# Moving the expert-tile loads from the sync queue to the scalar engine's queue, and flattening the sync engine's weight prefetch

A Trainium2 kernel in raw Bass, reviewed for correctness before it was run.

## The reference

~~~python
import numpy as np
import jax
import jax.numpy as jnp
def _softmax(x, axis=-1):
    return jax.nn.softmax(x, axis=axis)
def _gelu(x):
    return jax.nn.gelu(x, approximate=True)
def _silu(x):
    return jax.nn.silu(x)
def _sigmoid(x):
    return jax.nn.sigmoid(x)
def _layernorm(x, axis=-1, eps=1e-05):
    m = jnp.mean(x, axis=axis, keepdims=True)
    v = jnp.var(x, axis=axis, keepdims=True)
    return (x - m) / jnp.sqrt(v + eps)
def _scatter_add(tgt, idx, src, axis=0):
    return tgt.at[idx].add(src)
def _segment_sum(src, seg, n):
    return jax.ops.segment_sum(src, seg, n)
kernel_name = 'mk_flamingo_gated_d1_seqx_r4_484079'
def setup_inputs(seed: int=0):
    np.random.seed(seed)
    _w = jnp.asarray
    def _rec_inputs():
        import jax
        import jax.numpy as jnp
        _rk = jax.random.key(seed)
        x = -0.0002928 + 1 * jax.random.normal(jax.random.fold_in(_rk, 1), (16, 112, 256), jnp.float32)
        _lenS = 112 - jax.random.randint(jax.random.fold_in(_rk, 7), (16,), 0, max(1, 112 // 4) + 1, jnp.int32)
        _lenS2 = 375 - jax.random.randint(jax.random.fold_in(_rk, 8), (16,), 0, max(1, 375 // 4) + 1, jnp.int32)
        _ctx_1024P = jax.random.normal(jax.random.fold_in(_rk, 11), (16, 16, 256), jnp.float32)
        _ctx_1024c = jax.random.dirichlet(jax.random.fold_in(_rk, 511), 0.3 * jnp.ones((16,), jnp.float32), (16, 375))
        _ctx_1024t = jnp.einsum('bsk,bkd->bsd', _ctx_1024c, _ctx_1024P)
        _ctx_1024t = _ctx_1024t * jax.lax.rsqrt(jnp.mean(jnp.square(_ctx_1024t)) + 1e-12) * 0.953939
        ctx_1024 = -1.39393e-06 + 0.999914 * (_ctx_1024t + 0.3 * jax.random.normal(jax.random.fold_in(_rk, 611), (16, 375, 256), jnp.float32))
        fside_BxSxS2_0 = jax.random.uniform(jax.random.fold_in(_rk, 12), (16, 112, 375), jnp.float32, 0.0, 1)
        _validS = jnp.arange(112)[None, :] < _lenS[:, None]
        _validS2 = jnp.arange(375)[None, :] < _lenS2[:, None]
        _causal = jnp.tril(jnp.ones((112, 112), dtype=bool))
        mask_BxSxS2_ik1 = jnp.where(jnp.broadcast_to(_validS2[:, None, :], (16, 112, 375)), 1, 0).astype(jnp.int32)
        _g = jax.random.normal(jax.random.fold_in(_rk, 9001), (2, 1), jnp.float32)
        _g = jnp.sign(_g) * jnp.maximum(jnp.abs(_g), 1.0) + (_g == 0) * 1.0
        g_xattn = _g[0]
        g_ffn = _g[1]
        return (x, ctx_1024, fside_BxSxS2_0, mask_BxSxS2_ik1, g_xattn, g_ffn)
    x, ctx_1024, fside_BxSxS2_0, mask_BxSxS2_ik1, g_xattn, g_ffn = _rec_inputs()
    def _L0_xattn_setup():
        import jax, jax.numpy as jnp
        import numpy as np
        NUM_HEADS = 16
        HIDDEN = 256
        B, S = (2, 512)
        def _split_heads(x, H):
            b, s, d = x.shape
            return x.reshape(b, s, H, d // H).transpose(0, 2, 1, 3)
        key = jax.random.key(seed)
        ks = jax.random.split(key, 14)
        D = HIDDEN
        scale = 1.0 / np.sqrt(D)
        inp = {'query': jax.random.normal(ks[0], (B, S, D), jnp.float32), 'key_in': jax.random.normal(ks[1], (B, S, D), jnp.float32), 'value': jax.random.normal(ks[2], (B, S, D), jnp.float32), 'group_prob': jax.random.uniform(ks[3], (B, S, S), jnp.float32), 'mask': jax.random.randint(ks[4], (B, S, S), 0, 2, jnp.int32), 'wq_k': jax.random.normal(ks[5], (D, D), jnp.float32) * scale, 'wq_b': jnp.zeros((D,), jnp.float32), 'wk_k': jax.random.normal(ks[6], (D, D), jnp.float32) * scale, 'wk_b': jnp.zeros((D,), jnp.float32), 'wv_k': jax.random.normal(ks[7], (D, D), jnp.float32) * scale, 'wv_b': jnp.zeros((D,), jnp.float32), 'wo_k': jax.random.normal(ks[8], (D, D), jnp.float32) * scale, 'wo_b': jnp.zeros((D,), jnp.float32)}
        return inp
    _L0_xattn_all = _L0_xattn_setup()
    _L0_xattn_in = {k: v for k, v in _L0_xattn_all.items() if k in ('wq_k', 'wq_b', 'wk_k', 'wk_b', 'wv_k', 'wv_b', 'wo_k', 'wo_b')}
    del _L0_xattn_all
    def _L0_ffn_setup():
        import jax, jax.numpy as jnp
        import numpy as np
        D, H, O, E, TOPK = (256, 1024, 256, 8, 2)
        B, S = (4, 256)
        key = jax.random.key(seed)
        ks = jax.random.split(key, 12)
        std = 0.02
        return {'hidden_states': jax.random.normal(ks[0], (B, S, D), dtype=jnp.float32), 'norm_weight': jnp.ones((D,), dtype=jnp.float32), 'router_w': jax.random.normal(ks[1], (E, D), dtype=jnp.float32) * std, 'sw1': jax.random.normal(ks[2], (D, H), dtype=jnp.float32) * (1.0 / np.sqrt(D)), 'sb1': jnp.zeros((H,), dtype=jnp.float32), 'sw2': jax.random.normal(ks[3], (H, O), dtype=jnp.float32) * (1.0 / np.sqrt(H)), 'sb2': jnp.zeros((O,), dtype=jnp.float32), 'ew1': jax.random.normal(ks[4], (E, D, H), dtype=jnp.float32) * (1.0 / np.sqrt(D)), 'eb1': jnp.zeros((E, H), dtype=jnp.float32), 'ew2': jax.random.normal(ks[5], (E, H, O), dtype=jnp.float32) * (1.0 / np.sqrt(H)), 'eb2': jnp.zeros((E, O), dtype=jnp.float32)}
    _L0_ffn_all = _L0_ffn_setup()
    _L0_ffn_in = {k: v for k, v in _L0_ffn_all.items() if k in ('norm_weight', 'router_w', 'sw1', 'sb1', 'sw2', 'sb2', 'ew1', 'eb1', 'ew2', 'eb2')}
    del _L0_ffn_all
    return {'x': x, 'ctx_1024': ctx_1024, 'fside_BxSxS2_0': fside_BxSxS2_0, 'mask_BxSxS2_ik1': mask_BxSxS2_ik1, 'g_xattn': g_xattn, 'g_ffn': g_ffn, 'L0_xattn_wq_k': _L0_xattn_in['wq_k'], 'L0_xattn_wq_b': _L0_xattn_in['wq_b'], 'L0_xattn_wk_k': _L0_xattn_in['wk_k'], 'L0_xattn_wk_b': _L0_xattn_in['wk_b'], 'L0_xattn_wv_k': _L0_xattn_in['wv_k'], 'L0_xattn_wv_b': _L0_xattn_in['wv_b'], 'L0_xattn_wo_k': _L0_xattn_in['wo_k'], 'L0_xattn_wo_b': _L0_xattn_in['wo_b'], 'L0_ffn_norm_weight': _L0_ffn_in['norm_weight'], 'L0_ffn_router_w': _L0_ffn_in['router_w'], 'L0_ffn_sw1': _L0_ffn_in['sw1'], 'L0_ffn_sb1': _L0_ffn_in['sb1'], 'L0_ffn_sw2': _L0_ffn_in['sw2'], 'L0_ffn_sb2': _L0_ffn_in['sb2'], 'L0_ffn_ew1': _L0_ffn_in['ew1'], 'L0_ffn_eb1': _L0_ffn_in['eb1'], 'L0_ffn_ew2': _L0_ffn_in['ew2'], 'L0_ffn_eb2': _L0_ffn_in['eb2']}
def reference(x, ctx_1024, fside_BxSxS2_0, mask_BxSxS2_ik1, g_xattn, g_ffn, L0_xattn_wq_k, L0_xattn_wq_b, L0_xattn_wk_k, L0_xattn_wk_b, L0_xattn_wv_k, L0_xattn_wv_b, L0_xattn_wo_k, L0_xattn_wo_b, L0_ffn_norm_weight, L0_ffn_router_w, L0_ffn_sw1, L0_ffn_sb1, L0_ffn_sw2, L0_ffn_sb2, L0_ffn_ew1, L0_ffn_eb1, L0_ffn_ew2, L0_ffn_eb2):
    import jax
    import jax.numpy as jnp
    def _L0_xattn_ref(query, key_in, value, group_prob, mask, wq_k, wq_b, wk_k, wk_b, wv_k, wv_b, wo_k, wo_b):
        import jax, jax.numpy as jnp
        import numpy as np
        NUM_HEADS = 16
        HIDDEN = 256
        B, S = (2, 512)
        def _split_heads(x, H):
            b, s, d = x.shape
            return x.reshape(b, s, H, d // H).transpose(0, 2, 1, 3)
        H = NUM_HEADS
        dh = query.shape[-1] // H
        q = _split_heads(query @ wq_k + wq_b, H)
        k = _split_heads(key_in @ wk_k + wk_b, H)
        v = _split_heads(value @ wv_k + wv_b, H)
        logits = jnp.einsum('bhqd,bhkd->bhqk', q, k) / jnp.sqrt(jnp.asarray(dh, q.dtype))
        neg = (1.0 - mask.astype(q.dtype)) * -1000000000.0
        logits = logits + neg[:, None, :, :]
        attn = jax.nn.softmax(logits, axis=-1)
        attn = attn * group_prob[:, None, :, :]
        out = jnp.einsum('bhqk,bhkd->bhqd', attn, v)
        out = out.transpose(0, 2, 1, 3).reshape(query.shape[0], -1, H * dh)
        return out @ wo_k + wo_b
    def _L0_ffn_ref(hidden_states, norm_weight, router_w, sw1, sb1, sw2, sb2, ew1, eb1, ew2, eb2):
        import jax, jax.numpy as jnp
        import numpy as np
        D, H, O, E, TOPK = (256, 1024, 256, 8, 2)
        B, S = (4, 256)
        b, s, d = hidden_states.shape
        var = jnp.mean(jnp.square(hidden_states), axis=-1, keepdims=True)
        normed = hidden_states * jax.lax.rsqrt(var + 1e-08) * norm_weight
        shared = jnp.maximum(normed @ sw1 + sb1, 0.0) @ sw2 + sb2
        flat = normed.reshape(-1, d)
        T = flat.shape[0]
        probs = jax.nn.sigmoid(flat @ router_w.T)
        scores, idx = jax.lax.top_k(probs, TOPK)
        w = scores / (jnp.sum(scores, axis=-1, keepdims=True) + 1e-06)
        comb = jnp.zeros((T, E), dtype=flat.dtype)
        comb = comb.at[jnp.arange(T)[:, None], idx].add(w)
        h = jnp.maximum(jnp.einsum('td,edh->teh', flat, ew1) + eb1[None, :, :], 0.0)
        eo = jnp.einsum('teh,eho->teo', h, ew2) + eb2[None, :, :]
        routed = jnp.einsum('teo,te->to', eo, comb)
        return shared + routed.reshape(b, s, -1)
    x = x + jnp.tanh(g_xattn[0]) * _L0_xattn_ref(_layernorm(x, axis=-1), ctx_1024, ctx_1024, fside_BxSxS2_0, mask_BxSxS2_ik1, L0_xattn_wq_k, L0_xattn_wq_b, L0_xattn_wk_k, L0_xattn_wk_b, L0_xattn_wv_k, L0_xattn_wv_b, L0_xattn_wo_k, L0_xattn_wo_b)
    x = x + jnp.tanh(g_ffn[0]) * _L0_ffn_ref(_layernorm(x, axis=-1), L0_ffn_norm_weight, L0_ffn_router_w, L0_ffn_sw1, L0_ffn_sb1, L0_ffn_sw2, L0_ffn_sb2, L0_ffn_ew1, L0_ffn_eb1, L0_ffn_ew2, L0_ffn_eb2)
    return x
_drawn_inputs = setup_inputs
def setup_inputs(seed=0):
    import zlib
    import numpy as np
    out = dict(_drawn_inputs(seed))
    spreads = {'L0_xattn_wq_b': (0.0, 0.1),
     'L0_xattn_wk_b': (0.0, 0.1),
     'L0_xattn_wv_b': (0.0, 0.1),
     'L0_xattn_wo_b': (0.0, 0.1),
     'L0_ffn_norm_weight': (1.0, 0.2),
     'L0_ffn_sb1': (0.0, 0.1),
     'L0_ffn_sb2': (0.0, 0.1),
     'L0_ffn_eb1': (0.0, 0.1),
     'L0_ffn_eb2': (0.0, 0.1)}
    factors = {}
    for name, (base, spread) in spreads.items():
        noise = np.random.default_rng([zlib.crc32(name.encode()), seed]).standard_normal(out[name].shape)
        drawn = base * np.exp(spread * noise) if base else spread * noise
        out[name] = jnp.asarray(drawn.astype(out[name].dtype))
    for name, factor in factors.items():
        out[name] = (out[name] * factor).astype(out[name].dtype)
    return out
~~~

## The kernel before

This version passed the check below.

Parts that the change does not touch are left out, as marked.

~~~python
from contextlib import ExitStack
import concourse.bass as bass
from concourse import mybir
F32, F16, I32 = mybir.dt.float32, mybir.dt.float16, mybir.dt.int32
ALU = mybir.AluOpType
ACT = mybir.ActivationFunctionType
AX = mybir.AxisListType
P = 128
B, S, D = 16, 112, 256
S2, H = 375, 16
DH = D // H
T = B * S
NT = T // P
NTP = 8
KC = 3
KP = S2 // KC
ND = D // P
E, F = 8, 1024
NF = F // P
TILE = 256
ST = T // TILE
RT = (2 * T + E * (TILE - 1)) // TILE
ZT = -(-(RT + 2) // (B - 2))
ROWS = ZT * (B - 2) * TILE
assert ROWS >= (RT + 2) * TILE
RW = 2 * D + 4
YPAD = 4
YROWS = YPAD + 2 * T
SMALLS = 9
ZEROS = B - 2
QB = 4
QC = B // QB
Q_TILES = [range(-(-c * QB * S // P), -(-(c + 1) * QB * S // P)) for c in range(QC)]
W_ORDER = (1, 0, 2, 3)
HI, LO = 0, 1
PASSES = ((HI, HI), (HI, LO), (LO, HI))
ORDER = [h + d for h in range(0, H, 4) for d in (0, 2, 1, 3)]
SLOT = 64
STACK = 3 * DH
Q_PARTS, K_PARTS = (HI, LO, HI), (HI, HI, LO)
BACK = 2
LN_EPS, RMS_EPS = 1e-5, 1e-8
BIG = 3.0e38
def flamingo_block(nc, x, ctx, gp, mask, g_xattn, g_ffn, wq, bq, wk, bk, wv, bv, wo, bo, nw, router,
# ... lines 45 to 47 left out
    k_scratch = nc.dram_tensor("k_scratch", (B, H, STACK, S2), F16, kind="Internal").ap()
    q_scratch = nc.dram_tensor("q_scratch", (H, STACK, T), F16, kind="Internal").ap()
    x_sent = nc.dram_tensor("x_sent", (ROWS, RW), F16, kind="Internal").ap()
    y_back = nc.dram_tensor("y_back", (YROWS, D), F32, kind="Internal").ap()
    with ExitStack() as st:
        def sb(name, shape, dt):
            return st.enter_context(nc.sbuf_tensor(name, shape, dt))
        def sem(name):
            return st.enter_context(nc.semaphore(name))
# ... lines 57 to 65 left out
        q_stack = arena[:, :].bitcast(F16).rearrange("p (j t) -> p j t", j=H // 2)
        hid32 = arena[:, 0:NF * TILE].rearrange("p (f n) -> p f n", f=NF)
        hid = arena[:, NF * TILE:2 * NF * TILE].bitcast(F16).rearrange("p (a f n) -> p a f n", a=2, f=NF)
        back = arena[:, 0:NT * 2 * D].rearrange("p (i c d) -> p i c d", i=NT, c=2)
        xn2 = arena[:, 0:NT * D].rearrange("p (i d) -> p i d", i=NT)
# ... lines 71 to 115 left out
        est_i = sb("est_i", [P, 2, E], I32)
        tile_of = sb("tile_of", [P, E + 2], I32)
        token_row = sb("token_row", [P, NT], I32)
        words = sb("words", [P, TILE // P, 2], F32)
        dest = sb("dest", [P, TILE // P], I32)
        slots = sb("slots", [P, 2, NT], I32)
        w1s = sb("w1s", [P, ND, F], F32)
# ... lines 123 to 127 left out
        PAD = 2 * DH
# ... lines 129 to 131 left out
        NX = 2 * ND * F // 2 // D
        xin = sb("xin", [P, TILE // P, RW], F16)
        xT = sb("xT", [P, 2 * ND, TILE], F16)
        y_sb = sb("y_sb", [P, TILE // P, D], F32)
        zero = y_sb[:, :, :].rearrange("p a d -> p (a d)").bitcast(F16)
        ps = st.enter_context(nc.psum_tensor("ps", [P, 8, 512], F32))
        SC, PT, OB, PR = (0, 1), (2, 3), (4, 5), (6, 7)
        in_x, in_w = [sem(f"in_x{n}") for n in range(2)], [sem(f"in_wa{n}") for n in range(4)]
        in_small, in_bias = sem("in_small"), sem("in_bias")
        in_ctx = [sem(f"in_ctx{p}") for p in range(2)]
        in_mask = [sem(f"in_mask{p}") for p in range(2)]
        in_gp = [sem(f"in_gp{p}") for p in range(2)]
        consts = sem("consts")
        dve_step, act_step = sem("dve_step"), sem("act_step")
        dve_ask, act_ask, act_gave = sem("dve_ask"), sem("act_ask"), sem("act_gave")
# ... lines 147 to 165 left out
        gap_zero, pad_zero, sent_zero, sum_zero = sem("gap_zero"), sem("pad_zero"), sem("sent_zero"), sem("sum_zero")
        cnt_made, rank_mm, slot_made, tiles_made, scattered = (
            sem("cnt_made"), sem("rank_mm"), sem("slot_made"), sem("tiles_made"), sem("scattered"))
        in_w1, in_w2 = sem("in_w1"), sem("in_w2")
        in_b2 = sem("in_b2")
        w1_hi, w1_lo, w2_hi, w2_lo = sem("w1_hi"), sem("w1_lo"), sem("w2_hi"), sem("w2_lo")
        x_in = sem("x_in")
        xT_mm, xT_made = sem("xT_mm"), sem("xT_made")
        h_mm, h_relu, h_hi, h_split = sem("h_mm"), sem("h_relu"), sem("h_hi"), sem("h_split")
        y_mm, y_made, y_out, y_free = sem("y_mm"), sem("y_made"), sem("y_out"), sem("y_free")
        words_taken, word_made, dest_cmp = sem("words_taken"), sem("word_made"), sem("dest_cmp")
        back_in = [sem(f"back_in{n}") for n in range(NT // BACK)]
        mixed, out_done = sem("mixed"), sem("out_done")
        block = st.enter_context(nc.Block())
        SC_FREE, PROBS_FREE, PT_FREE, AT_FREE, O_FREE, Y_FREE = 2, 4, 2, 2, 2, 1
# ... lines 181 to 187 left out
        def _(sp):
            half = NT // 2
            w_of = (wq, wk, wv, wo)
            def load_x(n):
                rows = slice(n * half * P, (n + 1) * half * P)
                sp.dma_start(x_sb[:, n * half:(n + 1) * half], x_rows[rows].rearrange("(i p) d -> p i d", p=P)).then_inc(in_x[n], 16)
            def load_attention_weights(n):
                sp.dma_start(wstage[:, n], w_of[n].rearrange("(c p) n -> p c n", p=P)).then_inc(in_w[n], 16)
            def load_context(b, p):
                sp.dma_start(ctx_in[:, p], ctx[bass.ds(b, 1)].rearrange("a (c p) d -> p (a c) d", p=KP)).then_inc(in_ctx[p], 16)
            def load_sides(b, p):
                sp.dma_start(mask_in[:, p], mask[bass.ds(b, 1)].rearrange("a q k -> q (a k)")).then_inc(in_mask[p], 16)
                sp.dma_start(gp_in[:, p], gp[bass.ds(b, 1)].rearrange("a q k -> q (a k)")).then_inc(in_gp[p], 16)
            load_x(0)
            load_context(0, 0)
# ... lines 203 to 222 left out
            def restack_keys(b, p):
                for m in range(ND):
                    high, low = sp.compute_val(7 * b + 3 + m), sp.compute_val(2 * b + 1 + m)
                    sp.wait_ge(in_x[0], 16)
                    sp.wait_ge(prep_act, high)
                    sp.wait_ge(prep_lo, low)
                    heads = k_scratch[bass.ds(b, 1), m * H // ND:(m + 1) * H // ND].rearrange("a h r k -> (a h) r k")
                    for n, c in enumerate(K_PARTS):
                        sp.dma_start(heads[:, n * DH:(n + 1) * DH], kT[:, c, m]).then_inc(k_out, 16)
                    sp.wait_ge(k_out, 96 * b + 48 * m + 48)
                    for par in range(2):
                        lo, pairs = par * SLOT, slice(m * H // 2 // ND, (m + 1) * H // 2 // ND)
                        sp.dma_start(kst[lo:lo + STACK, p, pairs], heads.rearrange("(j e) r k -> e r j k", e=2)[par]
                                     ).then_inc(k_in[p][m], 16)
            def load_weights(e):
                if e > 0:
                    sp.wait_ge(w1_lo, e + 1)
# ... lines 240 to 247 left out
                sp.wait_ge(q_hi, ND * (c + 1))
                sp.wait_ge(q_lo, ND * (c + 1))
                for m in range(ND):
                    for n, a in enumerate(Q_PARTS):
                        sp.dma_start(q_scratch[m * H // ND:(m + 1) * H // ND, n * DH:(n + 1) * DH, cols], qT[:, a, m, cols]).then_inc(q_out, 16)
                sp.wait_ge(q_out, 96 * (c + 1))
                for par in range(2):
                    sp.dma_start(q_stack[par * SLOT:par * SLOT + STACK, :, cols],
                                 q_scratch[:, :, cols].rearrange("(j e) r t -> e r j t", e=2)[par]).then_inc(q_in[c], 16)
            restack_queries(0)
            sp.wait_ge(sent_zero, 1)
            def send_zeros(t):
                sp.dma_start(x_sent[bass.ds(t * ZT * TILE, ZT * TILE)].rearrange("(a p) c -> p a c", p=P),
                             zero[:, 0:RW].unsqueeze(1).to_broadcast([P, ZT * TILE // P, RW])).then_inc(z_done, 16)
            def step(t, p, more):
                if more:
                    turned, next_t = sp.compute_val(7 * t + 5), sp.compute_val(t + 1)
                    sp.wait_ge(in_x[0], 16)
                    sp.wait_ge(prep_mm, turned)
                    sp.wait_ge(ctx_lo, next_t)
                    sp.wait_ge(neg_made, next_t)
                    load_context(t + 2, p)
                    load_sides(t + 2, p)
                restack_keys(t + 1, 1 - p)
                if isinstance(t, int) and t + 1 < QC:
                    restack_queries(t + 1)
                if isinstance(t, int) and t + 1 == QC:
                    sp.wait_ge(small_T, 2)
                    sp.dma_start(w1s[:, :, :], sw1.rearrange("(c p) f -> p c f", p=P)).then_inc(in_w1, 16)
                    sp.wait_ge(w_lo, 4)
                    sp.dma_start(w2s[:, :, :], sw2.rearrange("(c p) d -> p c d", p=P)).then_inc(in_w2, 16)
                if more:
                    send_zeros(t)
            for t in range(QC + 1):
                step(t, t % 2, True)
            with sp.Fori(QC // 2, B // 2 - 2) as i:
                step(2 * i + 1, 1, True)
                step(2 * i + 2, 0, True)
            step(B - 3, 1, True)
            step(B - 2, 0, False)
            sp.wait_ge(w1_lo, 1)
            sp.wait_ge(w2_lo, 1)
            load_weights(0)
            sp.wait_ge(av_made, H // 2 * B + AT_FREE)
            sp.dma_start(b2_bc, eb2.partition_broadcast(P)).then_inc(in_b2, 16)
            def load_tile(r):
                sp.dma_start(xin[:, :, :], x_sent[bass.ds(r * TILE, TILE)].rearrange("(a p) c -> p a c", p=P)).then_inc(x_in, 16)
            load_weights(1)
            sp.wait_ge(scattered, 16 * 2 * NT)
            load_tile(0)
            sp.wait_ge(xT_mm, 1)
            sp.wait_ge(words_taken, 1)
            load_tile(1)
            sp.wait_ge(tiles_made, 1)
            for e in range(E):
                first = sp.value_load(tile_of[0:1, e:e + 1], min_val=e, max_val=RT)
                end = sp.value_load(tile_of[0:1, e + 1:e + 2], min_val=e + 1, max_val=RT)
                if e + 2 < E:
                    load_weights(e + 2)
                with sp.Fori(first, end) as r:
                    taken = sp.compute_val(r + 2)
                    sp.wait_ge(in_x[0], 16)
                    sp.wait_ge(xT_mm, taken)
                    sp.wait_ge(words_taken, taken)
                    load_tile(r + 2)
            done = sp.compute_val(end + Y_FREE)
            sp.wait_ge(in_x[0], 16)
            sp.wait_ge(y_free, done)
            for n in range(NT // BACK):
                sp.dma_start(back[:, n * BACK:(n + 1) * BACK].rearrange("p i c d -> p i (c d)"),
                             y_back[YPAD + n * BACK * 2 * P:YPAD + (n + 1) * BACK * 2 * P].rearrange("(i p c) d -> p i (c d)", p=P, c=2)
                             ).then_inc(back_in[n], 16)
            for n in range(NT // BACK):
                sp.wait_ge(mixed, (n + 1) * BACK)
                rows, tiles = slice(n * BACK * P, (n + 1) * BACK * P), slice(n * BACK, (n + 1) * BACK)
                sp.dma_start(out_rows[rows].rearrange("(i p) d -> p i d", p=P), x_sb[:, tiles]).then_inc(out_done, 16)
            sp.wait_ge(out_done, 16 * NT // BACK)
        @block.gpsimd
        def _(pool):
            pool.memset(ident[:, :], 0.0).then_inc(consts, 1)
            pool.wait_ge(consts, 1)
            pool.affine_select(out=ident[:, :], in_=ident[:, :], compare_op=ALU.not_equal, fill=1.0,
                               base=0, pattern=[[-1, P]], channel_multiplier=1).then_inc(consts, 1)
            pool.wait_ge(consts, 2)
            pool.tensor_copy(ident16[:, :], ident[:, :]).then_inc(consts, 1)
            pool.memset(ones16[:, :], 1.0).then_inc(consts, 1)
            pool.wait_ge(consts, 4)
            pool.memset(arena[32:64, :], 0.0).then_inc(gap_zero, 1)
            pool.wait_ge(gap_zero, 1)
            def make_neg(b, p, n):
                loaded = pool.compute_val(16 * n)
                pool.wait_ge(consts, 4)
                pool.wait_ge(in_mask[p], loaded)
                pool.tensor_scalar(neg[:, p], mask_in[:, p], 1.0e9, -1.0e9, ALU.mult, ALU.add).then_inc(neg_made, 1)
            def take_queries(b, p):
                rows = slice(0, SLOT + STACK)
                pool.tensor_copy(qb[rows, p], q_stack[rows, :, bass.ds(b * S, S)]).then_inc(qb_made, 1)
            def split_context(b, p, n, turned):
                loaded = pool.compute_val(16 * n)
                now = pool.compute_val(b + 1)
                pool.wait_ge(consts, 4)
                pool.wait_ge(in_ctx[p], loaded)
                if turned is not None:
                    pool.wait_ge(prep_mm, turned)
                pool.tensor_copy(ctx_pair[:, HI], ctx_in[:, p]).then_inc(ctx_hi, 1)
                pool.wait_ge(consts, 4)
                pool.wait_ge(ctx_hi, now)
                pool.tensor_tensor(ctx_pair[:, LO], ctx_in[:, p], ctx_pair[:, HI], ALU.subtract).then_inc(ctx_lo, 1)
            split_context(0, 0, 1, None)
            make_neg(0, 0, 1)
# ... lines 358 to 365 left out
            take_queries(1, 1)
            pool.memset(tri[:, :], 0.0).then_inc(consts, 1)
            pool.wait_ge(consts, 5)
            pool.affine_select(out=tri[:, :], in_=tri[:, :], compare_op=ALU.is_ge, fill=1.0,
                               base=0, pattern=[[-1, P]], channel_multiplier=1).then_inc(consts, 1)
            for e in range(E):
                pool.memset(order[:, e:e + 1], float(E - e)).then_inc(sum_zero, 1)
# ... lines 373 to 376 left out
            def step(t, p, n):
                turned = pool.compute_val(7 * t + 9)
                split_context(t + 2, p, n, turned)
                done = pool.compute_val(16 * t + 16 + SC_FREE)
                pool.wait_ge(consts, 4)
                pool.wait_ge(sc_read, done)
                make_neg(t + 2, p, n)
# ... lines 384 to 388 left out
            for c in range(2, QC):
                pool.wait_ge(q_in[c], 32)
            with pool.Fori(2, B // 2 - 1) as i:
                step(2 * i, 0, i + 2)
                step(2 * i + 1, 1, i + 2)
# ... lines 394 to 412 left out
            for i in range(NT):
                for j in range(2):
                    pool.indirect_dma_start(x_sent[:, :], bass.IndirectOffsetOnAxis(ap=slots[:, j, i:i + 1], axis=0),
                                            xpair[:, i], None).then_inc(scattered, 16)
            pool.wait_ge(tiles_made, 1)
            for e in range(E):
                first = pool.value_load(tile_of[0:1, e:e + 1], min_val=e, max_val=RT)
                end = pool.value_load(tile_of[0:1, e + 1:e + 2], min_val=e + 1, max_val=RT)
                if e + 1 < E:
                    split_low(e + 2, e % 2)
                with pool.Fori(first, end) as r:
                    made, gone = pool.compute_val(2 * r + 2 * ST + 4), pool.compute_val(32 * r + 32)
                    pool.wait_ge(consts, 4)
                    pool.wait_ge(y_made, made)
                    for a in range(TILE // P):
                        pool.indirect_dma_start(y_back[:, :], bass.IndirectOffsetOnAxis(ap=dest[:, a:a + 1], axis=0),
                                                y_sb[:, a], None).then_inc(y_out, 16)
                    pool.wait_ge(consts, 4)
                    pool.wait_ge(y_out, gone)
                    pool.sem_inc(y_free, 1)
        @block.scalar
        def _(act):
# ... lines 435 to 447 left out
            def prep_piece(b, k, p):
# ... lines 449 to 464 left out
                else:
                    act.activation(head_columns(p, 2, 3), bank(PR[0], KP, D).rearrange("p (c h d) -> p c h d", c=1, h=H),
                                   ACT.Copy).then_inc(prep_act, 1)
            def head_columns(p, first, end):
                return values_pad[p][:, first:end, 0:H * PAD].rearrange("p c (h e) -> p c h e", h=H)[:, :, :, DH:PAD]
            def take_sums(t, p):
                act.wait_ge(rT_mm, t + 1)
                act.wait_ge(o_read, t + O_FREE)
                act.activation(rT[:, :, :], turned_sums(p), ACT.Copy).then_inc(rT_made, 1)
            def split_out(t):
                act.wait_ge(o_read, t + 1 + O_FREE)
                act.activation(oT[:, HI, :, bass.ds(t * S, S)], o32[:, :, :], ACT.Copy).then_inc(oT_hi, 1)
            weights_high(W_ORDER[0])
            act.wait_ge(small_T, 1)
# ... lines 479 to 501 left out
            act.activation(gates[:, :], gates[:, :], ACT.Tanh).then_inc(act_gave, 1)
            def step(t, p, first=False, prep=True):
                act.wait_ge(rr_made, t + 1)
                pieces = {2: 0, 3: 1, 6: 2, 8: 3, 11: 4, 14: 5}
                for n in range(H):
                    act.wait_ge(sc_read, 16 * t + n + 1 + SC_FREE)
                    act.activation(probs[:, n % 4], probs[:, n % 4], ACT.Exp, bias=negmax[:, p, n:n + 1], scale=-1.0,
                                   accum_out=rowsum[:, p, ORDER[n]:ORDER[n] + 1]).then_inc(exp_made, 1)
                    if n == 0 and not first:
                        prep_piece(t, 6, p)
                    if prep and n in pieces:
                        prep_piece(t + 1, pieces[n], 1 - p)
                    if n == 5 and not first:
                        take_sums(t - 1, 1 - p)
                    if n == 8 and not first:
                        split_out(t - 1)
            step(0, 0, first=True)
            with act.Fori(0, B // 2 - 1) as i:
                step(2 * i + 1, 1)
                step(2 * i + 2, 0)
            step(B - 1, 1, prep=False)
            take_sums(B - 1, 1)
            split_out(B - 1)
            act.wait_ge(dve_ask, 2)
            act.activation(nrm[:, 1], nrm[:, 0], ACT.Sqrt).then_inc(act_gave, 1)
            def turned(i):
                act.wait_ge(n2_T, i + 1)
                act.activation(x2T[:, :, :, i * P:(i + 1) * P].rearrange("p a c t -> p (a c) t"),
                               ps[:, i % 4, 0:D].bitcast(F16).rearrange("p (c t) -> p c t", t=P), ACT.Copy).then_inc(n2_Ts, 1)
            act.wait_ge(root_made, 1)
            for i in range(NT):
                act.wait_ge(n2_made, i + 1)
                act.activation(xpair[:, i, 0:D], xn2[:, i], ACT.Copy, scale=nrm[:, 2, i:i + 1]).then_inc(n2_hi, 1)
                if i >= 2:
                    turned(i - 2)
            turned(NT - 2)
            turned(NT - 1)
            def split_high(n, p):
                act.wait_ge(in_w1, 16 * n + 16)
                act.activation(w1[:, p, HI], w1s[:, :, :], ACT.Copy).then_inc(w1_hi, 1)
            def activate(i, e):
                for f in range(NF):
                    act.wait_ge(h_mm, NF * i + (f | 1) + 1)
                    act.activation(hid32[:, f], ps[:, f // 2 % 4, f % 2 * TILE:(f % 2 + 1) * TILE], ACT.Relu,
                                   bias=b1[:, f, e:e + 1]).then_inc(h_relu, 1)
            def take_tile(r):
                act.wait_ge(xT_mm, r + 1)
                act.activation(xT[:, :, :], ps[:, 6, 0:2 * TILE].bitcast(F16).rearrange("p (c t) -> p c t", c=2 * ND),
                               ACT.Copy).then_inc(xT_made, 1)
            activate(0, E)
            split_high(1, 1)
            with act.Fori(1, ST) as i:
                activate(i, E)
            take_tile(0)
            act.wait_ge(dve_ask, 3)
            act.activation(top[:, 6:8], top[:, 6:8], ACT.Exp, scale=-1.0).then_inc(act_gave, 1)
            act.wait_ge(tiles_made, 1)
            for e in range(E):
                first = act.value_load(tile_of[0:1, e:e + 1], min_val=e, max_val=RT)
                end = act.value_load(tile_of[0:1, e + 1:e + 2], min_val=e + 1, max_val=RT)
                if e + 1 < E:
                    split_high(e + 2, e % 2)
                with act.Fori(first, end) as r:
                    activate(r + ST, e)
                    take_tile(r + 1)
        @block.tensor
        def _(pe):
            pe.wait_ge(consts, 3)
            pe.wait_ge(in_bias, 32)
            pe.transpose(bank(PR[0], P, 4), bcol_in[:, :], ident[0:4, 0:4]).then_inc(small_T, 1)
            def turn_x(tiles):
                for i in tiles:
                    pe.wait_ge(xn_made, i + 1)
                    if i >= 4:
                        pe.wait_ge(xn_lo, i - 3)
                    for c in range(ND):
                        mm = pe.transpose(ps[:, i % 4, c * P:(c + 1) * P], xn[:, i % NX, c * P:(c + 1) * P], ident[:, :])
                    mm.then_inc(xn_T, 1)
            def queries(c):
                pe.wait_ge(w_lo, 2)
                pe.wait_ge(xn_hi, Q_TILES[c].stop)
                pe.wait_ge(xn_lo, Q_TILES[c].stop)
                for m in range(ND):
                    if c > 0:
                        pe.wait_ge(q_lo, ND * (c - 1) + m + 1)
                    parts = [(w, a, k) for k in range(ND) for w, a in PASSES]
                    for j, (w, a, k) in enumerate(parts):
                        mm = pe.matmul(bank(OB[m], P, QB * S), wpair[:, 0, w, k, m * P:(m + 1) * P],
                                       xnT[:, a, k, c * QB * S:(c + 1) * QB * S], start=(j == 0), stop=(j == len(parts) - 1))
                    mm.then_inc(q_mm, 1)
            def turn_ctx(b, k):
                if k == 0:
                    pe.wait_ge(ctx_lo, b + 1)
                    if isinstance(b, int) and b == 0:
                        pe.wait_ge(small_out, 2)
                    else:
                        pe.wait_ge(prep_act, 7 * b)
                for a in range(2):
                    for c in range(KC):
                        mm = pe.transpose(turned_ctx(k)[:, a, c, 0:KP], ctx_pair[:, a, c, k * P:(k + 1) * P], ident16[0:KP, 0:KP])
                mm.then_inc(prep_mm, 1)
            def keys(b, m, part):
                if part == 0:
                    pe.wait_ge(prep_act, 7 * b + 2)
                    if isinstance(b, int) and b == 0 and m == 0:
                        pe.wait_ge(w_lo, 1)
                for j, (w, a) in enumerate(PASSES):
                    mm = pe.matmul(bank(PR[m], P, S2), wpair[:, 1, w, part, m * P:(m + 1) * P], ctxT[:, a, part],
                                   start=(part == 0 and j == 0), stop=(part == 1 and j == 2))
                if part == 1:
                    mm.then_inc(prep_mm, 1)
# ... lines 613 to 618 left out
            def vals(b, c, part):
                if c == 0 and part == 0:
                    pe.wait_ge(prep_lo, 2 * b + 2)
                    if isinstance(b, int) and b == 0:
                        pe.wait_ge(w_lo, 5)
                        pe.wait_ge(consts, 4)
                if c == 2 and part == 0:
                    pe.wait_ge(prep_act, 7 * b + 5)
# ... lines 627 to 664 left out
            def values(t, n, p):
# ... lines 666 to 669 left out
                for c in range(KC):
                    for k in (n, n + 1):
                        h = ORDER[k]
                        half, row = h // (H // ND), h % (H // ND) // 2 * PAD
                        first = h * PAD + (DH if h % 2 == 0 else 0)
                        mm = pe.matmul(ps[row:row + PAD, OB[p], half * S:(half + 1) * S], values_pad[p][:, c, first:first + PAD],
                                       probsT[:, k % 4, c], start=(h % 2 == 0 and c == 0), stop=(h % 2 == 1 and c == KC - 1))
                mm.then_inc(av_made, 1)
# ... lines 678 to 696 left out
            for n in range(4):
                scores(0, n, 0, 32)
            def step(t, p, loads, loaded, loaded_next, first=False, prep=True):
                for n in range(H):
                    turn_probs(t, n)
# ... lines 702 to 705 left out
                    if n % 2 == 0:
                        if n > 0:
                            values(t, n - 2, p)
                        elif not first:
                            values(t - 1, H - 2, 1 - p)
                    if n == 3 and not first:
                        turn_sums(t - 1, 1 - p)
                    if prep:
                        prep_slot(t + 1, n, 1 - p, loads)
            pe.wait_ge(small_out, 4)
            pe.wait_ge(w_lo, 6)
            step(0, 0, 1, 32, 32, first=True)
            with pe.Fori(0, B // 2 - 1) as i:
                step(2 * i + 1, 1, i + 2, i * 32 + 32, i * 32 + 64)
                step(2 * i + 2, 0, i + 2, i * 32 + 64, i * 32 + 64)
# ... lines 721 to 752 left out
            def turn_tile(r):
                pe.wait_ge(x_in, 16 * r + 16)
                for a in range(TILE // P):
                    for c in range(2 * ND):
                        mm = pe.transpose(ps[:, 6, 0:2 * TILE].bitcast(F16)[:, c * TILE + a * P:c * TILE + (a + 1) * P],
                                          xin[:, a, c * P:(c + 1) * P], ident16[:, :])
                mm.then_inc(xT_mm, 1)
            def hidden(p, rows):
                for f in range(NF):
                    parts = [(w, a, k) for k in range(ND) for w, a in PASSES]
                    for j, (w, a, k) in enumerate(parts):
                        mm = pe.matmul(ps[:, f // 2 % 4, f % 2 * TILE:(f % 2 + 1) * TILE], w1[:, p, w, k, f * P:(f + 1) * P],
                                       rows(a, k), start=(j == 0), stop=(j == len(parts) - 1))
                    mm.then_inc(h_mm, 1)
            def results(i, p):
                for a in range(TILE // P):
                    pe.wait_ge(y_made, 2 * i + a + 1)
                    for f in range(NF):
# ... lines 771 to 776 left out
            def shared_tile(i):
                hidden(0, lambda a, k: x2T[:, a, k, bass.ds(i * TILE, TILE)])
                if isinstance(i, int) and i == 0:
                    rank_pairs()
# ... lines 781 to 783 left out
            def rank_pairs():
                pe.wait_ge(consts, 6)
                pe.wait_ge(cnt_made, 1)
                rk = bank(PR[1], P, NT * E)
# ... lines 788 to 792 left out
            shared_tile(0)
            with pe.Fori(1, ST - 1) as i:
                shared_tile(i)
            shared_tile(ST - 1)
            pe.wait_ge(tiles_made, 1)
            for e in range(E):
                first = pe.value_load(tile_of[0:1, e:e + 1], min_val=e, max_val=RT)
                end = pe.value_load(tile_of[0:1, e + 1:e + 2], min_val=e + 1, max_val=RT)
                p = (e + 1) % 2
                pe.wait_ge(w1_lo, e + 2)
                pe.wait_ge(w2_lo, e + 2)
                with pe.Fori(first, end) as r:
                    pe.wait_ge(xT_made, r + 1)
                    hidden(p, lambda a, k: xT[:, a * ND + k])
# ... lines 807 to 809 left out
        def _(dve):
# ... lines 811 to 822 left out
            for i in range(NT):
                if i % (NT // 2) == 0:
                    dve.wait_ge(in_x[i // (NT // 2)], 16)
                last = dve.bn_stats(stats[:, i], x_sb[:, i])
            then(last)
# ... lines 828 to 887 left out
            def mask_scores(t, n, p):
                if n == 0:
                    dve.wait_ge(neg_made, t + 1)
                head = dve.compute_val(16 * t + n + 1)
                dve.wait_ge(neg_made, 1)
                dve.wait_ge(sc_made, head)
# ... lines 894 to 913 left out
            def split_out(t):
                dve.wait_ge(oT_hi, t + 1)
                cols = bass.ds(t * S, S)
                dve.tensor_tensor(oT[:, LO, :, cols], o32[:, :, :], oT[:, HI, :, cols], ALU.subtract).then_inc(oT_lo, 1)
            for n in range(3):
                mask_scores(0, n, 0)
            def step(t, p, first=False, prep=True):
                for n in range(H):
                    if n + 3 < H:
# ... lines 923 to 926 left out
                    if prep and n in (5, 7):
                        keys_low(t + 1, (n - 5) // 2)
                    if n == 1 and not first:
                        invert_sums(t - 1, 1 - p)
                    if n == 6 and not first:
                        divide(t - 1, 1 - p)
                    if n == 9 and not first:
                        split_out(t - 1)
            step(0, 0, first=True)
            with dve.Fori(0, B // 2 - 1) as i:
                step(2 * i + 1, 1)
                step(2 * i + 2, 0)
# ... lines 939 to 992 left out
            def place_pairs():
                dve.wait_ge(rank_mm, 2)
                then(dve.tensor_scalar(est_i[:, 0, :], ps[:, PR[1], NT * E:(NT + 1) * E], 1.0, float(TILE - 1), ALU.max, ALU.add))
                then(dve.tensor_scalar(est_i[:, 1, :], est_i[:, 0, :], TILE.bit_length() - 1, None, ALU.arith_shift_right))
                then(dve.tensor_copy(est[:, 0, E:2 * E], est_i[:, 1, :]))
                running(lambda k: est[:, k], E, E, 3)
                dve.tensor_copy(tile_of[:, 0:E + 1], est[:, 1, E - 1:2 * E]).then_inc(tiles_made, 1)
                then(dve.tensor_scalar(est[:, 4, 0:E], est[:, 1, E - 1:2 * E - 1], float(TILE), None, ALU.mult))
                then(dve.tensor_tensor(rt[:, 4], bank(PR[1], P, NT * E).rearrange("p (i e) -> p i e", e=E),
                                       est[:, 4, 0:E].unsqueeze(1).to_broadcast([P, NT, E]), ALU.add))
# ... lines 1003 to 1018 left out
            def shared_tile(i):
                split_hidden(i)
                for a in range(TILE // P):
                    dve.wait_ge(y_mm, 2 * i + a + 1)
                    row = bass.ds(2 * i + a, 1)
                    dve.scalar_tensor_tensor(x_sb[:, row].rearrange("p a d -> p (a d)"), ps[:, 4 + a, 0:D], gates[:, 1:2],
                                             x_sb[:, row].rearrange("p a d -> p (a d)"), ALU.mult, ALU.add).then_inc(y_made, 1)
# ... lines 1026 to 1032 left out
            then(dve.tensor_tensor(x_sb[:, :, :], x_sb[:, :, :], sb2_bc[:, :].unsqueeze(1).to_broadcast([P, NT, D]), ALU.add))
            with dve.Fori(3, ST) as i:
                shared_tile(i)
            dve.wait_ge(act_gave, 4)
# ... lines 1037 to 1045 left out
            def take_words(r):
                dve.wait_ge(x_in, 16 * r + 16)
                dve.tensor_copy(words[:, :, :], xin[:, :, 2 * D:RW].bitcast(F32)).then_inc(words_taken, 1)
            take_words(0)
            dve.wait_ge(tiles_made, 1)
            for e in range(E):
                first = dve.value_load(tile_of[0:1, e:e + 1], min_val=e, max_val=RT)
                end = dve.value_load(tile_of[0:1, e + 1:e + 2], min_val=e + 1, max_val=RT)
                if e + 1 < E:
                    split_high(e + 2, e % 2)
                with dve.Fori(first, end) as r:
                    split_hidden(r + ST)
                    dve.wait_ge(words_taken, r + 1)
                    dve.wait_ge(y_free, r + Y_FREE)
                    dve.scalar_tensor_tensor(dest[:, :], words[:, :, 1], float(E - e), words[:, :, 0], ALU.not_equal, ALU.add).then_inc(dest_cmp, 1)
                    dve.wait_ge(dest_cmp, 2 * r + 1)
                    dve.tensor_scalar(dest[:, 1:2], dest[:, 1:2], 2.0, None, ALU.max).then_inc(dest_cmp, 1)
                    take_words(r + 1)
                    for a in range(TILE // P):
                        dve.wait_ge(y_mm, 2 * r + 2 * ST + a + 1)
                        dve.tensor_tensor(y_sb[:, a], ps[:, 4 + a, 0:D], b2_bc[:, e], ALU.add).then_inc(y_made, 1)
# ... lines 1067 to 1071 left out
_INS = ['x', 'ctx_1024', 'fside_BxSxS2_0', 'mask_BxSxS2_ik1', 'g_xattn', 'g_ffn', 'L0_xattn_wq_k', 'L0_xattn_wq_b',
# ... lines 1073 to 1075 left out
_OUTS = [((B, S, D), 'float32')]
def kernel(**inputs):
    import numpy as _np
    import concourse.bacc as _bacc
    from concourse import mybir as _mybir
# ... lines 1081 to 1083 left out
    for name in _INS:
        a = _np.ascontiguousarray(inputs[name])
        arrays[f"in_{name}_dram"] = a
        args.append(nc.dram_tensor(f"in_{name}_dram", a.shape, _mybir.dt.from_np(a.dtype), kind="ExternalInput").ap())
    for i, (shape, dtype) in enumerate(_OUTS):
        dt = _mybir.dt.from_np(_np.dtype(dtype))
        args.append(nc.dram_tensor(f"out_{i}_dram", shape, dt, kind="ExternalOutput").ap())
# ... lines 1091 to 1095 left out
~~~

## The change

The loads of routed token tiles (`load_tile`) move from the SP queue to the ACT queue, next to `take_tile`, which already waits for the transposes that read `xin`. SP then needs no per-expert dynamic loop: it streams the expert weights in order and reads only the final tile count before it loads the results back. The explicit `xT_mm` waits before each load are dropped because ACT has passed the same wait in `take_tile`. Weight prefetch and tile prefetch no longer hold each other up on one queue.

~~~diff
--- before.py
+++ after.py
@@ -289,28 +289,13 @@
             sp.wait_ge(w2_lo, 1)
             load_weights(0)
             sp.wait_ge(av_made, H // 2 * B + AT_FREE)
             sp.dma_start(b2_bc, eb2.partition_broadcast(P)).then_inc(in_b2, 16)
-            def load_tile(r):
-                sp.dma_start(xin[:, :, :], x_sent[bass.ds(r * TILE, TILE)].rearrange("(a p) c -> p a c", p=P)).then_inc(x_in, 16)
             load_weights(1)
-            sp.wait_ge(scattered, 16 * 2 * NT)
-            load_tile(0)
-            sp.wait_ge(xT_mm, 1)
-            sp.wait_ge(words_taken, 1)
-            load_tile(1)
             sp.wait_ge(tiles_made, 1)
-            for e in range(E):
-                first = sp.value_load(tile_of[0:1, e:e + 1], min_val=e, max_val=RT)
-                end = sp.value_load(tile_of[0:1, e + 1:e + 2], min_val=e + 1, max_val=RT)
-                if e + 2 < E:
-                    load_weights(e + 2)
-                with sp.Fori(first, end) as r:
-                    taken = sp.compute_val(r + 2)
-                    sp.wait_ge(in_x[0], 16)
-                    sp.wait_ge(xT_mm, taken)
-                    sp.wait_ge(words_taken, taken)
-                    load_tile(r + 2)
+            for e in range(2, E):
+                load_weights(e)
+            end = sp.value_load(tile_of[0:1, E:E + 1], min_val=E, max_val=RT)
             done = sp.compute_val(end + Y_FREE)
             sp.wait_ge(in_x[0], 16)
             sp.wait_ge(y_free, done)
             for n in range(NT // BACK):
@@ -547,13 +532,19 @@
             def take_tile(r):
                 act.wait_ge(xT_mm, r + 1)
                 act.activation(xT[:, :, :], ps[:, 6, 0:2 * TILE].bitcast(F16).rearrange("p (c t) -> p c t", c=2 * ND),
                                ACT.Copy).then_inc(xT_made, 1)
+            def load_tile(r):
+                act.dma_start(xin[:, :, :], x_sent[bass.ds(r * TILE, TILE)].rearrange("(a p) c -> p a c", p=P)).then_inc(x_in, 16)
             activate(0, E)
             split_high(1, 1)
             with act.Fori(1, ST) as i:
                 activate(i, E)
+            act.wait_ge(scattered, 16 * 2 * NT)
+            load_tile(0)
             take_tile(0)
+            act.wait_ge(words_taken, 1)
+            load_tile(1)
             act.wait_ge(dve_ask, 3)
             act.activation(top[:, 6:8], top[:, 6:8], ACT.Exp, scale=-1.0).then_inc(act_gave, 1)
             act.wait_ge(tiles_made, 1)
             for e in range(E):
@@ -563,8 +554,12 @@
                     split_high(e + 2, e % 2)
                 with act.Fori(first, end) as r:
                     activate(r + ST, e)
                     take_tile(r + 1)
+                    taken = act.compute_val(r + 2)
+                    act.wait_ge(consts, 3)
+                    act.wait_ge(words_taken, taken)
+                    load_tile(r + 2)
         @block.tensor
         def _(pe):
             pe.wait_ge(consts, 3)
             pe.wait_ge(in_bias, 32)
~~~

## The check

The check is the build for the chip, then a run in the instruction-level simulator with its race detector on. The run must end, and the outputs must be finite and agree with the reference within bounds. The ways it can end:

A. it passes
B. a data race: two accesses to the same memory (SBUF, PSUM or DRAM) that nothing orders, a PSUM bank conflict among them
C. a semaphore race: a wait that different increments can meet, or an increment or clear that is not ordered with a wait and can change what the wait sees
D. deadlock or hang: instructions wait on each other for ever, whether the build finds the cycle, the simulator stops, or the run times out
E. NaN or inf turns up in an output or on the way
F. wrong values: finite, but they differ from the reference by more than the check allows
G. a read of memory that was never written or still holds another tile's data, or an access out of bounds
H. the build refuses the kernel: no space, an operand or instruction that the hardware rules do not allow, or a check of the builder such as low-precision accumulation
I. the chip stops the program with an error

## The review, before the run

**Order of ACT's prologue (least trusted).** The new ACT sequence after the shared tiles is:

1. `act.wait_ge(scattered, 16 * 2 * NT)`, `load_tile(0)`, `take_tile(0)`
2. `act.wait_ge(words_taken, 1)`, `load_tile(1)`
3. `act.wait_ge(dve_ask, 3)`, then the `top[:, 6:8]` Exp with `.then_inc(act_gave, 1)`

The visible increment of `words_taken` is in DVE's `take_words`. DVE's order is `dve.wait_ge(act_gave, 4)`, some hidden lines, `def take_words`, then `take_words(0)`. So `words_taken` reaches 1 only after `act_gave` has reached 4.

Counting `act_gave`: the gate Tanh and the `nrm` Sqrt (after `dve_ask` 2) give two. An answer to `dve_ask` 1 must sit in the hidden ACT lines, since the later asks are numbered 2 and 3. That makes 3 before this point, and the Exp is the fourth.

ACT therefore waits for `words_taken` >= 1 while `act_gave` is 3, and DVE waits for `act_gave` >= 4 while `words_taken` is 0. ACT runs in program order, so the Exp cannot pass the wait. This is a cycle of two.

In the earlier version the same `words_taken` wait stood on SP. ACT went from `take_tile(0)` straight to the Exp, DVE was released, and SP followed. Only the move to ACT closes the loop.

The other engines cannot break it:
- Pool can at most reach `split_low(2, 0)` and its expert work, which need ACT's later `split_high` or DVE's `y_made`.
- SP stops in `load_weights(2)`, which needs `w1_lo` >= 3.
- PE can start expert 0, but soon needs ACT's Relu.

The one escape would be a second, hidden answer to an early ask, making `act_gave` 4 already. The numbering of the asks speaks against it.

**`scattered` wait on ACT.** Safe. The earlier ACT already blocked in `take_tile(0)` on `xT_mm`, which needed the load, which needed `scattered`. Scatter needs slots from `place_pairs` and `xpair`, not the Exp.

**`xin` reuse.** `load_tile(r + 2)` overwrites the tile read by PE and DVE. ACT has passed `act.wait_ge(xT_mm, r + 2)` inside `take_tile(r + 1)`, and waits `words_taken` >= r + 2 itself. Both readers are ordered; for `load_tile(1)` the values are 1 and 1.

**Steady loop.** In trip r, DVE's `take_words(r + 1)` needs `x_in` >= 16(r + 2), given by `load_tile(r + 1)` in the previous trip. No cycle there, so only the prologue is at fault.

**`x_in` counts.** At most one tile load is in flight, because each next load waits for both consumers. Waits at 16r + 16 are met by full increments only. The Trainium skill's page "DMA: Bandwidth & Descriptors" says a load from ACT is HWDGE just as one from SP, so the counting does not change.

**Weights on SP.** `load_weights(e)` still waits `w1_lo` >= e + 1 before `w1s` is overwritten. The order 0 to 7 is unchanged, so `in_w1` counts match.

**SP tail.** `end` is read from `tile_of[0:1, E:E + 1]` after `tiles_made`, the same element as the last value before. `y_free` >= end + 1 still guards `back`, which aliases `hid`.

**Bounds.** `load_tile(r + 2)` reaches at most tile RT + 1, and `ROWS >= (RT + 2) * TILE` holds.

**Numerics, dtypes, PSUM.** Untouched. No operand or bank changes.

Chances: A 4, B 1, C 1, D 91, E 0.5, F 0.5, G 0.5, H 1, I 0.5.

Forecast: D

## The result

The version deadlocked.

~~~text
DeadlockException: Deadlock detected!
simulate(): machine quiescent with 30 timeline(s) still parked — deadlock:
  core 0 I-1793: parked on SemWait { wait: SyncWait { sync_type: semaphore, id: 200, ant_name: Some("words_taken"), wait_mode: sem_ge_imm, wait_value: Some(1), wait_reg: None }, receive_overhead_ns: 4 }
  core 0 I-4331: parked on DeviceAcquire { device: Engine { engine: PE, component: WAIT_STAGE }, role: OTHER, parts: DeviceParts { mask: 65535, mode: 0 } }
  core 0 I-4331: parked on SemWait { wait: SyncWait { sync_type: semaphore, id: 189, ant_name: Some("x_in"), wait_mode: sem_ge_reg, wait_value: None, wait_reg: Some("PE_tmp_4328") }, receive_overhead_ns: 29 }
  core 0 I-4332: parked on DeviceAcquire { device: Engine { engine: PE, component: WAIT_STAGE }, role: OTHER, parts: DeviceParts { mask: 65535, mode: 0 } }
  core 0 I-4333: parked on DeviceAcquire { device: Engine { engine: PE, component: WAIT_STAGE }, role: OTHER, parts: DeviceParts { mask: 65535, mode: 0 } }
  core 0 I-4334: parked on DeviceAcquire { device: Engine { engine: PE, component: WAIT_STAGE }, role: OTHER, parts: DeviceParts { mask: 65535, mode: 0 } }
  core 0 I-4335: parked on DeviceAcquire { device: Engine { engine: PE, component: WAIT_STAGE }, role: OTHER, parts: DeviceParts { mask: 65535, mode: 0 } }
  core 0 I-4336: parked on DeviceAcquire { device: Engine { engine: PE, component: WAIT_STAGE }, role: OTHER, parts: DeviceParts { mask: 65535, mode: 0 } }
  core 0 I-4337: parked on DeviceAcquire { device: Engine { engine: PE, component: WAIT_STAGE }, role: OTHER, parts: DeviceParts { mask: 65535, mode: 0 } }
  core 0 I-4338: parked on DeviceAcquire { device: Engine { engine: PE, component: WAIT_STAGE }, role: OTHER, parts: DeviceParts { mask: 65535, mode: 0 } }
  core 0 I-534: parked on SemWait { wait: SyncWait { sync_type: semaphore, id: 186, ant_name: Some("w1_lo"), wait_mode: sem_ge_imm, wait_value: Some(3), wait_reg: None }, receive_overhead_ns: 0 }
  core 0 I-6704: parked on SemWait { wait: SyncWait { sync_type: semaphore, id: 119, ant_name: Some("act_gave"), wait_mode: sem_ge_imm, wait_value: Some(4), wait_reg: None }, receive_overhead_ns: 7 }
  core 0 I-6706: parked on DeviceAcquire { device: Engine { engine: DVE, component: WAIT_STAGE }, role: OTHER, parts: DeviceParts { mask: 65535, mode: 0 } }
  core 0 I-6708: parked on DeviceAcquire { device: Engine { engine: DVE, component: WAIT_STAGE }, role: OTHER, parts: DeviceParts { mask: 65535, mode: 0 } }
[cut]
~~~

## The repair

A later version passed the same check. Against the failing version:

~~~diff
--- before.py
+++ after.py
@@ -285,18 +285,20 @@
                 step(2 * i + 2, 0, True)
             step(B - 3, 1, True)
             step(B - 2, 0, False)
             sp.wait_ge(w1_lo, 1)
             sp.wait_ge(w2_lo, 1)
             load_weights(0)
             sp.wait_ge(av_made, H // 2 * B + AT_FREE)
             sp.dma_start(b2_bc, eb2.partition_broadcast(P)).then_inc(in_b2, 16)
             load_weights(1)
+            sp.wait_ge(scattered, 16 * 2 * NT)
+            sp.dma_start(xin[:, :, :], x_sent[0:TILE].rearrange("(a p) c -> p a c", p=P)).then_inc(x_in, 16)
             sp.wait_ge(tiles_made, 1)
             for e in range(2, E):
                 load_weights(e)
             end = sp.value_load(tile_of[0:1, E:E + 1], min_val=E, max_val=RT)
             done = sp.compute_val(end + Y_FREE)
             sp.wait_ge(in_x[0], 16)
             sp.wait_ge(y_free, done)
             for n in range(NT // BACK):
                 sp.dma_start(back[:, n * BACK:(n + 1) * BACK].rearrange("p i c d -> p i (c d)"),
@@ -533,38 +535,39 @@
                 act.wait_ge(xT_mm, r + 1)
                 act.activation(xT[:, :, :], ps[:, 6, 0:2 * TILE].bitcast(F16).rearrange("p (c t) -> p c t", c=2 * ND),
                                ACT.Copy).then_inc(xT_made, 1)
             def load_tile(r):
                 act.dma_start(xin[:, :, :], x_sent[bass.ds(r * TILE, TILE)].rearrange("(a p) c -> p a c", p=P)).then_inc(x_in, 16)
             activate(0, E)
             split_high(1, 1)
             with act.Fori(1, ST) as i:
                 activate(i, E)
-            act.wait_ge(scattered, 16 * 2 * NT)
-            load_tile(0)
+            act.wait_ge(dve_ask, 3)
+            act.activation(top[:, 6:8], top[:, 6:8], ACT.Exp, scale=-1.0).then_inc(act_gave, 1)
             take_tile(0)
             act.wait_ge(words_taken, 1)
             load_tile(1)
-            act.wait_ge(dve_ask, 3)
-            act.activation(top[:, 6:8], top[:, 6:8], ACT.Exp, scale=-1.0).then_inc(act_gave, 1)
             act.wait_ge(tiles_made, 1)
             for e in range(E):
                 first = act.value_load(tile_of[0:1, e:e + 1], min_val=e, max_val=RT)
                 end = act.value_load(tile_of[0:1, e + 1:e + 2], min_val=e + 1, max_val=RT)
                 if e + 1 < E:
                     split_high(e + 2, e % 2)
                 with act.Fori(first, end) as r:
                     activate(r + ST, e)
                     take_tile(r + 1)
                     taken = act.compute_val(r + 2)
                     act.wait_ge(consts, 3)
                     act.wait_ge(words_taken, taken)
                     load_tile(r + 2)
+            loaded = act.compute_val(end * 16 + 32)
+            act.wait_ge(consts, 3)
+            act.wait_ge(x_in, loaded)
         @block.tensor
         def _(pe):
             pe.wait_ge(consts, 3)
             pe.wait_ge(in_bias, 32)
             pe.transpose(bank(PR[0], P, 4), bcol_in[:, :], ident[0:4, 0:4]).then_inc(small_T, 1)
             def turn_x(tiles):
                 for i in tiles:
                     pe.wait_ge(xn_made, i + 1)
                     if i >= 4:
~~~

## Which parts matter

Each of these was run through the same check:

- only the part of the repair at lines 294 to 294 (from `sp.wait_ge(tiles_made, 1)`) of the failing version: failed with a data race ("RaceCondition: Single-core race (core 0) / WRITE(xin) without proper synchronization with prior op READ(xin) which is PE instruction #3607, but this WRITE is only synchronized with PE instructions through #3606. The current op is SDMA packets on HWDGE queue of Activation (qActDynamicHW) engines 0,1,2,3,4,5,6,7,8,9,10,11,12,13,14,15 (#0 on engine 0). / Prior Instruction I-4189 :  PE Matmult wait:S[x_in]>=16 out=[dt.float16@ps_set+6144:[[8192, 128], [1, 128]]] in=[dt.float16@ident16_set:[[128, 128], [1, 128]], dt.float16@xin_set:[[1032, 128], [1, 128]]] st")
- the repair without its part at lines 542 to 543 (from `act.wait_ge(scattered, 16 * 2 * NT)`) of the failing version: failed with a data race ("RaceCondition: Single-core race (core 0) / WRITE(xin) without proper synchronization with prior op READ(xin) which is PE instruction #3607, but this WRITE is only synchronized with PE instructions through #3606. The current op is SDMA packets on HWDGE queue of Activation (qActDynamicHW) engines 0,1,2,3,4,5,6,7,8,9,10,11,12,13,14,15 (#0 on engine 0). / Prior Instruction I-4193 :  PE Matmult wait:S[x_in]>=16 out=[dt.float16@ps_set+6144:[[8192, 128], [1, 128]]] in=[dt.float16@ident16_set:[[128, 128], [1, 128]], dt.float16@xin_set:[[1032, 128], [1, 128]]] st")
- the repair without its part at lines 547 to 548 (from `act.wait_ge(dve_ask, 3)`) of the failing version: gave wrong values ("output 0 (16, 112, 256): relative error 1.647e+00 (under 2e-2 is asked for); farthest at (0, 60, 248): -7.382819175720215 for 2.686814785003662")
- the repair without its part at lines 562 to 562 (from `@block.tensor`) of the failing version: failed with a semaphore race ("SemaphoreRace: The program ends on core 0 but no engine of the core is ordered after these semaphore increments. Wait for each on core 0 before the program ends (a plain Pool drain also waits for Pool's own DMAs): /   semaphore $189 x_in: Activation (I-2336) (incremented it to 304)")
- only the part of the repair at lines 542 to 543 (from `act.wait_ge(scattered, 16 * 2 * NT)`) of the failing version: deadlocked, as before
- only the part of the repair at lines 547 to 548 (from `act.wait_ge(dve_ask, 3)`) of the failing version: deadlocked, as before

## Why

**The fault.** On ACT, the new prologue places a wait ahead of the increment that the other side needs first. In code order ACT now runs:

1. `act.wait_ge(scattered, 16 * 2 * NT)`, `load_tile(0)`, `take_tile(0)`
2. `act.wait_ge(words_taken, 1)`, `load_tile(1)`
3. `act.wait_ge(dve_ask, 3)`, then the Exp over `top[:, 6:8]` with `.then_inc(act_gave, 1)`

DVE runs `dve.wait_ge(act_gave, 4)` first and `take_words(0)`, which increments `words_taken`, later. ACT's wait precedes its increment of `act_gave`, and DVE's wait precedes its increment of `words_taken`, so neither can move.

The tool shows both ends: I-1793 parked on `words_taken` >= 1, I-6704 parked on `act_gave` >= 4. Among the printed waits, the constant 1 fits only ACT's line, since the printed DVE wait on `words_taken` is for `r + 1`.

Two other waiters follow from this. PE is parked on `x_in` against a register value; the next load is `load_tile(1)`, behind ACT's stuck wait. SP is parked on `w1_lo` >= 3, which is `load_weights(2)`; ACT's `split_high(2, 0)`, further down ACT's stream, is the high half of the split that must come before it.

In the earlier version the same `words_taken` wait stood on SP, so ACT went from `take_tile(0)` to the Exp.

**What removes it.** The part at lines 542 to 543 puts the `dve_ask` wait and the Exp ahead of `take_tile(0)` and of the `words_taken` wait. It also deletes ACT's load of tile 0, so it needs the part at line 294, where SP loads tile 0.

- Alone, 542 to 543 still deadlocks. By the code no engine then loads tile 0, so `take_tile(0)` waits for ever. That is a different hang from the first; its parked list is not printed.
- Line 294 alone, or the repair without 542 to 543, loads tile 0 from both SP and ACT. ACT's load has no wait for PE's transposes, hence the race on `xin`.
- Without 547 to 548 the run ends. The hang is gone, but the in-place Exp runs twice, which fits the wrong values. Deleting those lines alone leaves no Exp over `top[:, 6:8]`, so `act_gave` falls short and it deadlocks.

The reorder is a true cure: the cycle no longer exists.

**A second fault behind the first.** Line 562 has nothing to do with the deadlock. Without it the program reaches its end and the tool reports `x_in` "incremented it to 304". That is 19 loads of 16: tiles 0 and 1, and one per trip of 17 trips. `end * 16 + 32` with `end` = 17 is 304. The failing version also lacks this wait; the deadlock came first.

**Not settled.** Why the earlier version, whose SP loop had the same lookahead load, passed without such a wait is not shown. Nor is it shown that tile 0 had to move to SP. A smaller repair would keep ACT's `load_tile(0)` and `take_tile(0)`, move the Exp directly after them, ahead of `act.wait_ge(words_taken, 1)`, and add the final `x_in` wait (not run).

## On a chip

The deadlock would hang a chip too, since ACT and DVE each wait on a semaphore that only the other's later instruction raises; this rests on the code and on the Trainium skill's page "Debugging Trainium Hangs", which lists unsatisfiable semaphore waits as a cause of kernel hangs. Nothing shown says whether the unawaited last load, the second fault, would do harm on a chip.

## The review in hindsight

The forecast was right. The deciding step was setting DVE's order, `dve.wait_ge(act_gave, 4)` before `take_words(0)`, against ACT's order, and counting `act_gave` to 3 from the numbering of the asks. The tool's two parked waits match it.

There is one real flaw. "No cycle there, so only the prologue is at fault" missed the end of the program. The review counted `load_tile(r + 2)` up to tile RT + 1 for bounds, but did not ask who waits for the last load. The diff shows loads numbered up to `end + 1` on ACT, with no wait on `x_in` after ACT's loop. The run without line 562 shows that this fails by itself. What "`x_in` counts" says of the counting holds, but that paragraph does not ask about the end of the program either.

Smaller: "soon needs ACT's Relu" was not where PE stopped. PE was parked on `x_in`, waiting for a load that ACT had not issued.

## What to carry to other kernels

When a wait moves from one engine's stream to another's, list every increment that now stands after it, and check whether the engine that must satisfy the wait needs any of them first, directly or through another engine. Here SP could block on `words_taken` without holding up the Exp; ACT, which still had the Exp to run, could not. When DMAs move to another queue, also check who waits for the last one before the program ends, lookahead loads included. When a load is moved, delete the old one in the same step: here two loads of one tile gave a race, and with none, by the code, `take_tile(0)` waits for ever.
